# A change to a kernel

A Trainium2 kernel in raw Bass. Each change is traced through the code before it is run; then its result is given, and at the end why.

## The inputs

From the reference program:

~~~python
kernel_name = 'mk_xattn_seq_d4_seqx_r4_c736e4'
~~~

The reference program's inputs, by name, type and shape:

~~~text
x: float32 [8, 512, 256]
ctx_1024: float32 [8, 512, 256]
mask_SxS_fc0: float32 [512, 512]
L0_xattn_ln1_g: float32 [256]
L0_xattn_ln1_b: float32 [256]
L0_xattn_attn_qkv_w: float32 [768, 256]
L0_xattn_attn_qkv_b: float32 [768]
L0_xattn_attn_proj_w: float32 [256, 256]
L0_xattn_attn_proj_b: float32 [256]
L0_xattn_ln2_g: float32 [256]
L0_xattn_ln2_b: float32 [256]
L0_xattn_q_w: float32 [256, 256]
L0_xattn_q_b: float32 [256]
L0_xattn_k_w: float32 [256, 256]
L0_xattn_k_b: float32 [256]
L0_xattn_v_w: float32 [256, 256]
L0_xattn_v_b: float32 [256]
L0_xattn_ca_proj_w: float32 [256, 256]
L0_xattn_ca_proj_b: float32 [256]
L0_xattn_ln3_g: float32 [256]
L0_xattn_ln3_b: float32 [256]
L0_xattn_fc_w: float32 [1024, 256]
L0_xattn_fc_b: float32 [1024]
L0_xattn_proj_w: float32 [256, 1024]
L0_xattn_proj_b: float32 [256]
L1_xattn_Wq: float32 [256, 256]
L1_xattn_bq: float32 [256]
L1_xattn_Wk: float32 [256, 256]
L1_xattn_bk: float32 [256]
L1_xattn_Wv: float32 [256, 256]
L1_xattn_bv: float32 [256]
L1_xattn_Wo: float32 [256, 256]
L1_xattn_bo: float32 [256]
L1_xattn_ln_gamma: float32 [256]
L1_xattn_ln_beta: float32 [256]
L2_xattn_attn_ln_w: float32 [256]
L2_xattn_attn_ln_b: float32 [256]
L2_xattn_q_w: float32 [256, 256]
L2_xattn_q_b: float32 [256]
L2_xattn_k_w: float32 [256, 256]
L2_xattn_v_w: float32 [256, 256]
L2_xattn_v_b: float32 [256]
L2_xattn_o_w: float32 [256, 256]
L2_xattn_o_b: float32 [256]
L2_xattn_cross_ln_w: float32 [256]
L2_xattn_cross_ln_b: float32 [256]
L2_xattn_cq_w: float32 [256, 256]
L2_xattn_cq_b: float32 [256]
L2_xattn_ck_w: float32 [256, 256]
L2_xattn_cv_w: float32 [256, 256]
L2_xattn_cv_b: float32 [256]
L2_xattn_co_w: float32 [256, 256]
L2_xattn_co_b: float32 [256]
L2_xattn_mlp_ln_w: float32 [256]
L2_xattn_mlp_ln_b: float32 [256]
L2_xattn_fc1_w: float32 [1024, 256]
L2_xattn_fc1_b: float32 [1024]
L2_xattn_fc2_w: float32 [256, 1024]
L2_xattn_fc2_b: float32 [256]
L3_xattn_ln_g: float32 [256]
L3_xattn_ln_b: float32 [256]
L3_xattn_wq: float32 [256, 1024]
L3_xattn_bq: float32 [1024]
L3_xattn_wkv: float32 [256, 2048]
L3_xattn_bkv: float32 [2048]
L3_xattn_wo: float32 [1024, 256]
L3_xattn_bo: float32 [256]
~~~

## The kernel

This version passes the check below. Parts that the changes do not touch are left out, as marked.

~~~python
from contextlib import ExitStack
import numpy as np
import concourse.bass as bass
from concourse import mybir
F32 = mybir.dt.float32
F32R = mybir.dt.float32r
BF16 = mybir.dt.bfloat16
ALU = mybir.AluOpType
ACT = mybir.ActivationFunctionType
AX = mybir.AxisListType
P = 128
NB = 8
S = 512
E = 256
NT = S // P
NC = E // P
H = 16
HD = E // H
HS = 64
# ... lines 20 to 24 left out
ATTN = {SELF0: (False, True, False), CROSS0: (True, False, False), CROSS1: (True, False, False),
# ... lines 26 to 29 left out
UNITS = 2 * NB
G = 4
# ... lines 32 to 39 left out
N_COLS = 92
R_V, R_O = 0, 5
N_ROWS = 13
C_ID, C_MQ, C_MK = 0, P, 2 * P
BASE = 1
WCOLS = 4096
def program(nc, x_in, ctx_in, ctx_rows_in, masks_in, shapes_in, cols_in, rows_in, wts, out):
    es = ExitStack()
    with es:
# ... lines 49 to 57 left out
        stk = sb("stk", [P, 32, S], F32R)
        hi = sb("hi", [P, 2, S], F32R)
        lo = sb("lo", [P, 2, S], F32R)
# ... lines 61 to 65 left out
        hT = sb("hT", [P, NC, S])
        mrows = sb("mrows", [P, S])
        few = sb("few", [P, 2, 32])
        spread = nc.dram_tensor("spread", (2, 2 * G, S), F32, kind="Internal").ap()
# ... lines 70 to 113 left out
        LA = pb("LA")
        LB = pb("LB")
        LBt = LB[:, :].rearrange("p (t n) -> p t n", t=2)
# ... lines 117 to 137 left out
        la_full, la_free = sem("la_full"), sem("la_free")
        hi_done, wq_scaled = sem("hi_done"), sem("wq_scaled")
        stack_in = [[sem(f"stack_in{g}_{kind}") for kind in "kq"] for g in range(2)]
# ... lines 141 to 145 left out
        st_full, st_masked, ex_done = sem("st_full"), sem("st_masked"), sem("ex_done")
# ... lines 147 to 151 left out
        op_full, op_evac, x_done = sem("op_full"), sem("op_evac"), sem("x_done")
# ... lines 153 to 163 left out
        def wait(eng, s, v):
            if not isinstance(v, int) or v > 0:
                eng.wait_ge(s, v)
        QUANT_STEPS = 18
        JOINED = (CROSS0, SELF2, CROSS2)
        SCALED = {s: n + 1 for n, s in enumerate([*ATTN, SELF3])}
        def waits(eng, *pairs, apart=False):
            pairs = [(s, v if isinstance(v, int) else eng.to_reg(v)) for s, v in pairs]
            if apart and any(not isinstance(v, int) for _, v in pairs):
                eng.wait_ge(pool_ready, 1)
            for s, v in pairs:
                wait(eng, s, v)
# ... lines 176 to 178 left out
        def addmask_of(s):
            return ATTN[s][2]
        def xt(b, t, n=1):
            return X[:, bass.ds(NT * b + t, n), :]
        def wq(s, m):
            return W[s % 2][:, 512 * m:512 * m + 512].rearrange("p (c o) -> p c o", c=NC)
        def stages(u):
            return dict(a=u < UNITS - 2, m=-1 <= u < UNITS - 1, b=0 <= u < UNITS, tail=u >= 1, op=u >= 2)
        def run_slots(eng, s, slot):
            for u in range(0 if s in JOINED else -2, UNITS if s + 1 in JOINED else UNITS + 1):
                on = stages(u)
                if s in JOINED and u == 0:
                    on.update(tail=True, op=True)
                if s + 1 in JOINED and u >= UNITS - 2:
                    on.update(a=True, m=True)
                slot(u, u % 4, u // 2, (u // 2 + 1) // 2, on)
        def a_of(s, u, b):
            return (s + 1, b + 1 - NB) if isinstance(u, int) and u >= UNITS - 2 else (s, b + 1)
        def m_of(s, u):
# ... lines 198 to 204 stand in the diff
            names = [(name, c) for name in ("tc", "tx") for c in range(NC)] if bs < 0 else []
            if more:
                names += [("kq", n) for n in range(4)] + [("v", 0)]
            if turn:
                names += [(TURNS[r], 0)]
            if more:
                names += [("v", 1)]
            if turn:
                names += [(TURNS[r], 1)]
            return names + ([("o", 0)] if bs >= 1 else [])
        JOB_NO = {}
        for place in [(-1, R3 - 1)] + [(bs, r) for bs in range(NB + 1) for r in range(R3)]:
# ... lines 217 to 220 left out
        class Unit3:
            def __init__(self, bs, r, k=0):
                self.bs, self.r, self.k = bs, r, k
                self.b, self.v = bs + 2 * k, R3 * bs + r + 2 * R3 * k
                self.static = isinstance(k, int)
                self.on = 0 <= bs < NB
                self.more = (bs, r) in [(-1, R3 - 1)] or (self.on and R3 * bs + r + 1 < UNITS3)
                self.tail = R3 * bs + r >= 1
# ... lines 229 to 251 left out
        def _(sp):
            def load_weights(s):
                n = WCOLS if s in MLP_NO else WCOLS // 2
                sp.dma_start(W[s % 2][:, 0:n], wts[s]).then_inc(w_in[s], 16)
                if s in ATTN_NO:
                    r = R_V + ATTN_NO[s]
                    sp.dma_start(brow[:, s % 2, 0, :], rows_in[r:r + 1, :].broadcast_to([P, E])).then_inc(brow_in[s % 2], 16)
                load_output_bias(s)
            def load_output_bias(s):
                r = R_O + s
                sp.dma_start(brow[:, s % 2, 1, :], rows_in[r:r + 1, :].broadcast_to([P, E])).then_inc(brow_in[s % 2], 16)
            sp.dma_start(X[:, 0:NT, :], x_in[:, 0:NT, :]).then_inc(x_loaded, 16)
            sp.dma_start(cols[:, :], cols_in).then_inc(consts_in, 16)
            sp.dma_start(shp, shapes_in).then_inc(consts_in, 16)
            for h in range(2):
                sp.dma_start(cols3[HS * h:HS * h + HS, :], cols_in[h:P:2, C_Q3:C_Q3 + 16]).then_inc(cols3_in, 16)
            sp.dma_start(ident[:, :], shapes_in[:, C_ID:C_ID + P]).then_inc(consts_in, 16)
            load_weights(0)
            sp.dma_start(X[:, NT:NB * NT, :], x_in[:, NT:NB * NT, :]).then_inc(x_loaded, 16)
            def load_ctx(b, par):
                sp.dma_start(ctxT[:, par, :, :], ctx_in[:, bass.ds(NC * b, NC), :]).then_inc(ctx_in_sem[par], 16)
            def attention(s):
                cross, causal, addmask = ATTN[s]
# ... lines 275 to 288 stand in the diff
                    if on["b"]:
# ... lines 290 to 311 stand in the diff
                    sp.dma_start(stk[lo_p:lo_p + 2, G * g:G * g + G, :].bitcast(F32),
                                 mrows[32 * g:32 * g + 2 * G, :]).then_inc(mrow_in[g], 16)
                def move(U, half, g, GBu):
                    waits(sp, (ov_evac, 2 * U + g + 1),
                          (at_ready, BASE + U - 1),
                          (op_full, BASE + 2 * GBu))
                    sp.dma_start(raw[64 * g:64 * g + 64, half, :], ovs[0:P:2, g, :]).then_inc(ov_moved[g], 16)
                    sp.dma_start(few[64 * g:64 * g + 64, half, :], ovs[1:P:32, g, :].rearrange("h (c n) -> h c n", n=32)).then_inc(ov_moved[g], 16)
                def spread_rows(U, half):
                    sp.wait_ge(recip_done, U + 1)
                    sp.dma_start(spread[half].rearrange("h (c n) -> (h c) n", n=32), few[:, half, :]).then_inc(spread_out, 16)
                def widen(U, half):
                    waits(sp, (spread_out, 16 * (U + 1)), (at_ready, BASE + U))
                    rows = spread[half].rearrange("h (a n) -> h a n", a=1).broadcast_to([2 * G, HD, S])
                    sp.dma_start(sums[:, half, :], rows).then_inc(spread_in, 16)
                if cross and s not in JOINED:
                    load_ctx(0, 0)
                    load_ctx(1, 1)
                def with_stack1(u, c, b, p, on):
                    slot(u, c, b, p, dict(on, stack1=on["m"]))
                run_slots(sp, s, with_stack1)
            def layer3(s):
                for part in (2, 3):
                    sp.dma_start(W[0][:, 2048 * (part - 2):2048 * (part - 1)],
                                 wts[s][:, 2048 * part:2048 * part + 2048]).then_inc(w3_late, 16)
                def load_ctx_rows(b):
                    sp.dma_start(XH[:, :, :], ctx_rows_in[:, bass.ds(NT * b, NT), :]).then_inc(ctx_rows_loaded, 16)
                def slot(u):
                    if u.r == 0 and u.norm_next:
                        turned = JOB_NO[-1, R3 - 1, ("tx", 1)] if u.bs == 0 else JOB_NO[u.bs - 1, 2, ("tx", 1)] + 64 * u.k
                        sp.wait_ge(job3_full, turned + 1)
                        load_ctx_rows(u.b + 1)
                    if u.r == R3 - 1 and u.out:
                        sp.wait_ge(job3_free, job3(u, "o") + 1)
                        sp.dma_start(out[:, bass.ds(NT * (u.b - 1), NT), :], xt(u.b - 1, 0, NT)).then_inc(stored, 16)
                    if u.bs == NB:
                        for t in range(NT):
                            sp.wait_ge(job3_free, JOB_NO[NB, t, ("o", 0)] + 1)
                            sp.dma_start(out[:, NT * (NB - 1) + t:NT * (NB - 1) + t + 1, :], xt(NB - 1, t)).then_inc(stored, 16)
                load_ctx_rows(0)
                run_slots3(sp, slot)
                sp.wait_ge(stored, 16 * (NB - 1 + NT))
            def load_next(s):
                wait(sp, x_done, NB * s)
                if s + 1 < SELF3:
                    load_weights(s + 1)
                elif s + 1 == SELF3:
                    sp.dma_start(qk3_raw[:, :], wts[SELF3][:, 0:WCOLS]).then_inc(w_in[SELF3], 16)
                    load_output_bias(SELF3)
                if s == CROSS1:
                    sp.dma_start(mask_q, masks_in[:, 0:NT, :]).then_inc(masks_loaded, 16)
                    sp.dma_start(mask_k, masks_in[:, NT:2 * NT, :]).then_inc(masks_loaded, 16)
# ... lines 364 to 366 left out
            sp.wait_ge(pool_ready, 1)
            for s in range(8):
                if s not in JOINED:
                    wait(sp, x_done, NB * s)
# ... lines 371 to 377 left out
        def _(pe):
            def mm(o, l, r, start=True, stop=True):
                return nc.tensor.matmul(o, l, r, start=start, stop=stop)
            def transpose_x(s, b, c, bank):
                if c == 0:
                    pe.wait_ge(xh_ready, NB * s + b + 1)
                return turn_tiles(c, bank)
# ... lines 385 to 388 left out
            def attention(s):
                n = ATTN_NO[s]
                def slot(u, c, b, p, on):
                    half, par = c % 2, c // 2
                    U, GB = UNITS * n + u, NB * n + b
                    GB1 = NB * n + b + 1
                    sa, ba = a_of(s, u, b)
                    if on["a"]:
                        cross_a = ATTN[sa][0]
                        source = ctxT[:, 1 - par] if cross_a else hT
                    se, _ = end_of(s, u, b)
                    if isinstance(u, int) and u == UNITS - 2 and on["a"]:
                        weights_ready(s + 1)
                    turned = 2 * U + (2 if on["b"] else 0) + (1 if on["m"] else 0)
                    for i in range(8):
                        g = i // 4
                        if on["m"] and i % 4 == 0:
                            for kind in range(2):
                                pe.wait_ge(stack_in[g][kind], 48 * (U + 2))
                        if on["b"] and i % 4 == 0:
                            pe.wait_ge(mrow_in[g], 16 * (U + 1))
                        for j in range(4):
                            if j % 2 == 0:
                                for jj in (j, j + 1):
                                    if on["m"]:
                                        max_tile(ATTN[m_of(s, u)][1], U + 1, 1 - half, i, jj)
                                    if on["b"]:
                                        score_tile(U, half, i, jj)
                            at = (i, j)
                            if j == (3 if ATTN[s][1] else 1) and on["b"] and i > 0:
                                values(ATTN[s][1], U, half, par, i - 1)
                            causal_e = ATTN[s - 1 if isinstance(u, int) and u == 0 and s in JOINED else s][1]
                            if at == (0, 3 if causal_e else 1) and on["tail"]:
# ... lines 422 to 447 stand in the diff
                    if c == 0:
                        job(GBj, k)
                    last = mm(LA[:, :], w[:, c, P * half:P * half + P], source[:, c, :], c == 0, c == NC - 1)
                    if c == NC - 1:
                        last.then_inc(la_full, 1)
                def project_values(GBj, w, source, j, t):
                    if t == 0:
                        job(GBj, J_V + j)
                    tok = slice(P * (2 * j + t), P * (2 * j + t) + P)
                    for c in range(NC):
                        last = mm(LAt[:, t, :], source[:, c, tok], w[:, c, :], c == 0, c == NC - 1)
                    if t == 1:
                        last.then_inc(la_full, 1)
                def max_tile(causal, U, half, i, qt):
                    step = 4 * i + qt
                    at, bank = 32 * U + step, MAXB[step % 3]
                    wait(pe, mx_red, at - (1 if step < 2 else 2))
                    lo_p, k_n = 64 * half, P * (qt + 1) if causal else S
                    q = stk[lo_p:lo_p + 3 * HD, i, P * qt:P * qt + P]
                    mm(bank[:, 0:k_n], q, stk[lo_p:lo_p + 3 * HD, 8 + i, 0:k_n]).then_inc(mx_full, 1)
                def score_tile(U, half, i, h):
                    _, causal, addmask = ATTN[s]
                    at, head, kt = 32 * U + 4 * i + h, G * (i // 4) + h, i % 4
                    wait(pe, ex_done, at - 1)
                    lo_p, q0 = 64 * half, P * kt if causal else 0
                    k = stk[lo_p:lo_p + ROWS, 8 + head, P * kt:P * kt + P]
                    last = mm(ST[h % 2][:, q0:S], k, stk[lo_p:lo_p + ROWS, head, q0:S], True,
# ... lines 475 to 478 left out
                    last.then_inc(st_full, 1)
                def values(causal, U, half, vpar, i):
                    g, kt = i // 4, i % 4
                    if kt == 0:
                        wait(pe, ov_evac, 2 * U + g)
                    pe.wait_ge(*((cleared, 8 * U + i + 1) if causal else (ex_done, 4 * (8 * U + i + 1))))
                    q0 = P * kt if causal else 0
                    for h in range(G):
# ... lines 487 to 489 left out
                def turn_max(U, half, g, ops):
                    pe.wait_ge(max_split, 2 * U + g + 1)
                    wait(pe, mt_evac, 2 * U + g)
                    wait(pe, op_evac, BASE + ops)
# ... lines 494 to 496 left out
                def project_out(so, GBo, j, t, turned):
                    if t == 0:
                        pe.wait_ge(at_ready, BASE + 2 * (GBo + 1))
                        wait(pe, mt_evac, turned)
                        wait(pe, op_evac, BASE + 2 * GBo + j)
# ... lines 502 to 504 left out
                    if t == 1:
                        last.then_inc(op_full, 1)
                run_slots(pe, s, slot)
            def mlp(s):
# ... lines 509 to 511 left out
                def turn(b):
                    MB = NB * m + b
                    for c, bank in enumerate((LA, LB)):
                        wait(pe, ml_evac, 2 * (MB - 1) + c + 1)
                        transpose_x(s, b, c, bank).then_inc(ml_full, 1)
                def batch(b, more):
                    MB = NB * m + b
                    pe.wait_ge(ml_evac, 2 * (MB + 1))
                    for f in range(NF):
                        wait(pe, gelu_done, NF * MB + f - 3)
# ... lines 522 to 527 left out
                    for j in range(2):
                        wait(pe, pr_evac, 2 * (MB - 1) + j + 1)
# ... lines 530 to 539 left out
            def layer3(s):
# ... lines 541 to 580 left out
                def scores(u, t):
                    pair, qt, T = t // NT, t % NT, u.step(t)
                    k_n, tok = P * (qt + 1), slice(P * qt, P * qt + P)
                    for h in range(2):
                        if not u.static or T >= 2:
                            pe.wait_ge(ex3_done, 2 * T - 3 + h)
                        rows = slice(HS * h, HS * h + HS)
                        q, k = (QK[rows, u.r % 2, pair, kind, :] for kind in (1, 0))
                        mm(S3[h][t % 2][:, 0:k_n], q[:, tok], k[:, 0:k_n]).then_inc(sc3_full, 1)
                def turn(u, t):
                    qt, T = t % NT, u.step(t)
                    for h in range(2):
                        pe.wait_ge(nm3_done, 2 * T + h + 1)
                        wait(pe, tp3_evac[h], T)
# ... lines 595 to 598 left out
                def values(u, pair):
# ... lines 600 to 602 left out
                    wait(pe, at3_done, Q)
# ... lines 604 to 609 left out
                def free_bank(n):
                    wait(pe, job3_free, n)
                def project(u, n):
                    free_bank(job3(u, "kq", n))
                    kind, bl = n % 2, 2 * ((u.r + 1) % R3) + n // 2
                    even = (u.bs + (u.r + 1) // R3) % 2
                    w, source = ((w_k, cT3[even]), (w_q, hT3[even]))[kind]
                    for c in range(NC):
                        last = mm(JOB3[:, :], w[:, c, P * bl:P * bl + P], source[:, c, :], c == 0, c == NC - 1)
                    last.then_inc(job3_full, 1)
                def project_values(u, j):
                    free_bank(job3(u, "v", j))
                    rv, even = (u.r + 1) % R3, (u.bs + (u.r + 1) // R3) % 2
                    for t in range(2):
                        tok = slice(P * (2 * j + t), P * (2 * j + t) + P)
                        for c in range(NC):
                            last = mm(JOB3t[:, t, :], cT3[even][:, c, tok], w_v[:, c, E * rv:E * rv + E], c == 0, c == NC - 1)
                    last.then_inc(job3_full, 1)
                def turn_batch(u, name, c, N):
                    if c == 0:
                        pe.wait_ge(xh_ready, N + 1)
# ... lines 631 to 654 left out
            for s in range(8):
                if s not in JOINED:
                    wait(pe, x_done, NB * s)
                    pe.wait_ge(w_in[s], 16)
                if s in ATTN:
                    if s == CROSS1:
                        pe.wait_ge(quant, 4)
                        pe.wait_ge(ones_set, 1)
                        mm(LA[:, 0:4], ones, qabs[:, :]).then_inc(quant_pe, 1)
                        pe.wait_ge(quant, QUANT_STEPS)
                    if s not in JOINED:
# ... lines 666 to 674 left out
        def _(act):
# ... lines 676 to 678 left out
            def attention(s):
                cross, causal, addmask = ATTN[s]
                n = ATTN_NO[s]
                def slot(u, c, b, p, on):
                    half, U, GB1 = c % 2, UNITS * n + u, NB * n + b + 1
                    sa, _ = a_of(s, u, b)
                    for i in range(8):
                        for h in range(G):
                            if on["b"]:
                                exp_tile(u, U, i, h)
                            at = (i, h)
                            causal_e = ATTN[s - 1 if isinstance(u, int) and u == 0 and s in JOINED else s][1]
                            if at == ((1, 0) if causal_e else (0, 2)) and on["tail"]:
# ... lines 692 to 707 stand in the diff
                        wait(act, stack_in[g][kind], 48 * (U + 2))
                    at = (C_K, C_Q)[kind] + 2 * ATTN_NO[sa] + half
                    nc.scalar.activation(hi[:, kind, :], LA[:, :], ACT.Identity, bias=cols[:, at:at + 1]).then_inc(hi_done, 1)
                def product_out(U, g):
                    act.wait_ge(pv_done, 8 * U + 4 * (g + 1))
                    wait(act, ov_moved[g], 32 * U)
                    nc.scalar.activation(ovs[:, g, :], OUT[:, :], ACT.Copy).then_inc(ov_evac, 1)
                def exp_tile(u, U, i, h):
                    at, q0 = 32 * U + 4 * i + h, P * (i % 4) if causal else 0
                    if h == 0:
                        wait(act, pv_done, 8 * U + i - 1)
                    if addmask and h not in MASKED_BY_PE:
                        act.wait_ge(st_masked, 8 * u + i + 1)
                    else:
                        act.wait_ge(st_full, at + 1)
                    nc.scalar.activation(Pr[:, i % 2, h, q0:S], ST[h % 2][:, q0:S], ACT.Exp).then_inc(ex_done, 1)
                def rows_out(U, g):
                    act.wait_ge(mt_full, 2 * U + g + 1)
                    wait(act, mrow_in[g], 16 * U)
                    nc.scalar.activation(mrows[32 * g:32 * g + 2 * G, :], LB[0:2 * G, :], ACT.Copy).then_inc(mt_evac, 1)
                run_slots(act, s, slot)
            def mlp(s):
                m = MLP_NO[s]
                def turned(b):
                    for c, bank in enumerate((LA, LB)):
                        act.wait_ge(ml_full, 2 * (NB * m + b) + c + 1)
                        nc.scalar.activation(hT[:, c, :], bank[:, :], ACT.Identity, **scale_shift(s, c)).then_inc(ml_evac, 1)
# ... lines 735 to 747 left out
            def layer3(s):
# ... lines 749 to 777 left out
                def projected(u, n):
                    act.wait_ge(job3_full, job3(u, "kq", n) + 1)
                    kind, bl = n % 2, 2 * ((u.r + 1) % R3) + n // 2
# ... lines 781 to 783 left out
                def turned_out(u, t):
                    pair, qt, T = t // NT, t % NT, u.step(t)
                    act.wait_ge(tp3_full, 2 * T + 1)
                    if qt == 0:
                        wait(act, pv3_done, 2 * u.v + pair - 1)
# ... lines 789 to 802 left out
            for s in range(8):
                if s not in JOINED:
                    wait(act, x_done, NB * s)
                if s in ATTN:
# ... lines 807 to 812 left out
        def _(dve):
            def statistics(N, rows, t):
                if t == 0:
                    wait(dve, ln_mv, NT * N)
                nc.vector.bn_stats(st6[:, t, :], rows).then_inc(ln_stats, 1)
            def combine(N):
                waits(dve, (xh_ready, N), apart=True)
                for t in range(NT):
                    waits(dve, (ln_stats, NT * N + t + 1), apart=True)
                    nc.vector.bn_aggr(mv[:, t, :], st6[:, t, :]).then_inc(ln_mv, 1)
            def layer_norm(N, tile):
                for t in range(NT):
                    statistics(N, tile(t), t)
                combine(N)
            def layer_norm_x(N, b):
                layer_norm(N, lambda t: xt(b, t))
            def add_to_x(b, j, bank, done):
                nc.vector.tensor_tensor(xt(b, 2 * j, 2), bank, xt(b, 2 * j, 2), ALU.add).then_inc(done, 1)
            def attention(s):
                cross, causal, addmask = ATTN[s]
                n = ATTN_NO[s]
                def slot(u, c, b, p, on):
                    half, par = c % 2, c // 2
# ... lines 836 to 842 stand in the diff
                            wait(dve, max_split, 2 * (U + 1) - 3 + i // 4)
                        for j in range(4):
                            if on["m"]:
                                max_tile(m_of(s, u), U + 1, 1 - half, i, j)
# ... lines 847 to 867 stand in the diff
                    waits(dve, (mx_full, at + 1), apart=addmask or causal)
                    bank, m = MAXB[(4 * i + qt) % 3], mx[:, half, i // 4, qt, i % 4:i % 4 + 1]
                    if addmask:
                        nc.vector.tensor_tensor_reduce(bank[:, :], bank[:, :], mask_q[:, qt, :], 1.0, -3.0e38,
                                                       ALU.add, ALU.max, m).then_inc(mx_red, 1)
                    elif causal:
                        k_n = P * (qt + 1)
                        nc.vector.tensor_tensor_reduce(bank[:, 0:k_n], bank[:, 0:k_n], later0[:, S - k_n:S], 1.0, -3.0e38,
                                                       ALU.add, ALU.max, m).then_inc(mx_red, 1)
                    else:
                        nc.vector.tensor_reduce(m, bank[:, :], AX.X, ALU.max).then_inc(mx_red, 1)
                def add_mask(u, U, i, h):
                    at = 32 * U + 4 * i + h
                    dve.wait_ge(st_full, at + 1)
# ... lines 882 to 887 left out
                def low_part(sa, U, half, kind):
                    dve.wait_ge(hi_done, 2 * (U + 2) + kind + 1)
                    at = (C_K, C_Q)[kind] + 2 * ATTN_NO[sa] + half
                    nc.vector.scalar_tensor_tensor(lo[:, kind, :], LA[:, :], cols[:, at:at + 1], hi[:, kind, :].bitcast(F32),
                                                   ALU.add, ALU.subtract).then_inc(la_free, 1)
                def values_out(sa, GBj, vpar, j):
                    dve.wait_ge(la_full, JOBS * GBj + J_V + j + 1)
                    to = Vh[:, vpar, 2 * j:2 * j + 2, :, :].rearrange("p t h (d two) -> p t h d two", two=2)[:, :, :, :, 0]
                    bias = brow[:, sa % 2, 0:1, :].rearrange("p t (h d) -> p t h d", h=H).broadcast_to([P, 2, H, HD])
                    nc.vector.tensor_tensor(to, LAt[:, :, :].rearrange("p t (h d) -> p t h d", h=H), bias, ALU.add).then_inc(la_free, 1)
# ... lines 898 to 921 left out
            def quantize():
# ... lines 923 to 929 left out
                nc.vector.tensor_scalar(gam, LA[:, 0:4], 1.0 / (E * E), None, ALU.mult).then_inc(quant, 1)
# ... lines 931 to 946 left out
            def layer3(s):
# ... lines 948 to 980 left out
                def smallest(u, t):
                    qt, T = t % NT, u.step(t)
                    k_n = P * (qt + 1)
                    for h in range(2):
                        waits(dve, (sc3_full, 2 * T + h + 1), apart=True)
# ... lines 986 to 992 left out
                def turned_out(u, t):
                    pair, qt, T = t // NT, t % NT, u.step(t)
                    dve.wait_ge(tp3_full, 2 * T + 2)
                    if qt == 0:
                        wait(dve, pv3_done, 2 * u.v + pair - 1)
# ... lines 998 to 1000 left out
                def values_out(u, j):
                    if j == 0 and u.on:
                        wait(dve, pv3_done, 2 * u.v)
                    dve.wait_ge(job3_full, job3(u, "v", j) + 1)
                    nc.vector.tensor_copy(V3[:, (u.r + 1) % 2, 2 * j:2 * j + 2, :], JOB3t[:, :, :]).then_inc(job3_free, 1)
# ... lines 1006 to 1026 left out
            for n, done in enumerate((op_full, op_evac, at_ready)):
                nc.vector.memset(qst[:, n:n + 1], 0.0).then_inc(done, BASE)
# ... lines 1029 to 1045 left out
            for s in range(8):
                if s not in JOINED:
                    wait(dve, x_done, NB * s)
# ... lines 1049 to 1060 left out
        def _(pool):
            def layer_norm(N, rows, turned=None, turned_at=0):
                rows_scale(N)
                rows_centre(N, rows, turned, turned_at)
                rows_times(N)
            def rows_scale(N):
                waits(pool, (ln_mv, NT * (N + 1)),
                      (xh_ready, N), apart=True)
                nc.gpsimd.tensor_scalar(rstd[:, 0, :], mv[:, :, 1], EPS, None, ALU.add).then_inc(ln_pool, 1)
                pool.wait_ge(ln_pool, 3 * N + 1)
                nc.gpsimd.tensor_tensor(rstd[:, 1, :], rstd[:, 0, :], mhalf[:, :], ALU.pow).then_inc(ln_pool, 1)
            def rows_centre(N, rows, turned=None, turned_at=0):
                pool.wait_ge(ln_pool, 3 * N + 2)
                if turned is not None:
                    wait(pool, turned, turned_at)
                nc.gpsimd.tensor_tensor(XH[:, :, :], rows, mv[:, :, 0:1].broadcast_to([P, NT, E]),
                                        ALU.subtract).then_inc(ln_pool, 1)
            def rows_times(N):
                pool.wait_ge(ln_pool, 3 * N + 3)
                nc.gpsimd.tensor_tensor(XH[:, :, :], XH[:, :, :], rstd[:, 1, :].rearrange("p (t a) -> p t a", a=1).broadcast_to([P, NT, E]),
                                        ALU.mult).then_inc(xh_ready, 1)
            def add_bias(s, b):
                bias = brow[:, s % 2, 1:2, :].broadcast_to([P, NT, E])
                nc.gpsimd.tensor_tensor(xt(b, 0, NT), xt(b, 0, NT), bias, ALU.add).then_inc(x_done, 1)
            def split_max(half, g, hi_sem, lo_sem, at):
                nc.gpsimd.tensor_copy(mhl[:, half, g, :, 0:G], mx[:, half, g, :, :]).then_inc(hi_sem, 1)
                pool.wait_ge(hi_sem, at + 1)
                nc.gpsimd.tensor_tensor(mhl[:, half, g, :, G:2 * G], mx[:, half, g, :, :],
                                        mhl[:, half, g, :, 0:G].bitcast(F32), ALU.subtract).then_inc(lo_sem, 1)
            def attention(s):
                n = ATTN_NO[s]
                causal = ATTN[s][1]
# ... lines 1093 to 1125 stand in the diff
                    add_bias(*end_of(s, u, b))
                def clear(U, i):
                    waits(pool, (ex_done, 4 * (8 * U + i + 1)), apart=True)
                    q0 = P * (i % 4)
                    tile = Pr[:, i % 2, :, q0:q0 + P]
                    nc.gpsimd.affine_select(tile, tile, [[0, G], [1, P]], ALU.is_ge, 0.0, 0, -1).then_inc(cleared, 1)
                def maxima(U, half, g):
                    waits(pool, (mx_red, 32 * U + 16 * (g + 1)),
                          (mt_full, 2 * (U - 2) + g + 1), apart=True)
                    split_max(half, g, max_hi, max_split, 2 * U + g)
                run_slots(pool, s, slot)
            def mlp(s):
                m = MLP_NO[s]
                def batch(b, more):
                    if more:
                        layer_norm(NB * s + b + 1, xt(b + 1, 0, NT), ml_full, 2 * (NB * m + b + 1))
                    pool.wait_ge(pr_evac, 2 * (NB * m + b + 1))
                    add_bias(s, b)
                layer_norm(NB * s, xt(0, 0, NT))
# ... lines 1145 to 1148 left out
            def layer3(s):
                def slot(u):
                    for t in range(STEPS3):
                        if t >= 1 and u.on:
                            normalize(u, t - 1)
                        if t == 0 and u.tail:
# ... lines 1155 to 1159 left out
                def normalize(u, t):
                    qt, T = t % NT, u.step(t)
                    k_n = P * (qt + 1)
                    waits(pool, (inv3_done, T + 1), apart=True)
# ... lines 1164 to 1166 left out
                def norm_part(u, t):
                    N = norm3(u.b + 1, u.r - 1)
# ... lines 1169 to 1177 left out
                def add_bias(b):
                    bias = brow[:, s % 2, 1:2, :].broadcast_to([P, NT, E])
                    nc.gpsimd.tensor_tensor(xt(b, 0, NT), xt(b, 0, NT), bias, ALU.add).then_inc(xb3_done, 1)
# ... lines 1181 to 1188 left out
            for half in range(2):
                lo_p = 64 * half + 32
                pool.wait_ge(pool_init, half + 1)
                nc.gpsimd.memset(stk[lo_p:lo_p + 32, 8:16, :].bitcast(F32), -1.0).then_inc(pool_init, 1)
# ... lines 1193 to 1196 left out
            nc.gpsimd.tensor_scalar(cols[:, C_Q:C_Q + 10], cols[:, C_Q:C_Q + 10], HD ** -0.5, None, ALU.mult).then_inc(pool_init, 1)
# ... lines 1198 to 1203 left out
            for s in range(8):
                if s not in JOINED:
                    wait(pool, x_done, NB * s)
# ... lines 1207 to 1235 left out
def kernel(**inputs):
# ... lines 1237 to 1241 left out
    weights, cols, rows = [None] * 8, np.zeros((P, N_COLS), np.float32), np.zeros((N_ROWS, E), np.float32)
# ... lines 1243 to 1293 left out
~~~

## The check

Each version is built for the chip and then run in the instruction-level simulator with its race detector on. The run must end, and the outputs must be finite and agree with the reference within bounds. A version can fail by a data race, a semaphore race, a deadlock, NaN or inf, wrong values, a read of memory that it has not written, or a refusal by the build. The simulator fills memory that was never written with NaN and refuses most reads of bytes that still belong to an earlier tile.

## Change 1, to the kernel above

~~~diff
--- before.py
+++ after.py
@@ -198,7 +198,15 @@
             return s + 1 if isinstance(u, int) and u == UNITS - 1 else s
         def end_of(s, u, b):
             return (s - 1, NB - 1) if isinstance(u, int) and u == 0 else (s, b - 1)
-        J_T, J_K, J_Q, J_V, JOBS = 0, (2, 6), (3, 7), 4, 8
+        J_T, J_K, J_Q, J_V, JOBS = 0, (2, 4), (3, 5), 6, 8
+        def norm_of(s, u):
+            if u == -2:
+                return s, 0
+            if u % 2 and (u + 1 < UNITS - 2 or s + 1 in JOINED and u < UNITS):
+                return a_of(s, u + 1, (u + 1) // 2)
+            return None
+        def sums_of(s, u):
+            return u >= 3 or u == 1 and s in JOINED
         TURNS = {1: "tc", 2: "tx"}
         def jobs_of(bs, r):
             more, turn = R3 * bs + r + 1 < UNITS3, r in TURNS and 0 <= bs < NB - 1
@@ -275,14 +283,11 @@
                 n = ATTN_NO[s]
                 def slot(u, c, b, p, on):
                     half, U, GB = c % 2, UNITS * n + u, NB * n + b
-                    if isinstance(u, int) and u == 1:
+                    if u == 2:
                         load_next(s)
-                    loads_ctx = not isinstance(u, int) or 2 <= u < UNITS - 2
-                    if cross and half == 0 and loads_ctx:
-                        sp.wait_ge(la_full, JOBS * (GB - 1) + J_K[1] + 1)
-                        load_ctx(b + 1, 1 - c // 2)
                     if on["stack1"]:
-                        stack(U + 1, 1 - half, 1, GB + half)
+                        for kind in range(2):
+                            stack(U + 1, 1 - half, 1, GB + half, kind)
                     if on["tail"]:
                         move(U - 1, 1 - half, 1, GB - 1 + half)
                         spread_rows(U - 1, 1 - half)
@@ -290,22 +295,26 @@
                         max_rows(U, half, 1)
                     if on["tail"]:
                         widen(U - 1, 1 - half)
+                    if cross and half == 0 and 0 <= b < NB - 2:
+                        sp.wait_ge(la_full, JOBS * (GB + 1))
+                        load_ctx(b + 2, c // 2)
+                    if on["a"]:
+                        stack(U + 2, half, 0, GB + 1, 0)
+                    if on["b"]:
+                        move(U, half, 0, GB)
+                    if on["a"]:
+                        stack(U + 2, half, 0, GB + 1, 1)
                     if on["m"]:
                         max_rows(U + 1, 1 - half, 0)
-                    if on["a"]:
-                        stack(U + 2, half, 0, GB + 1)
-                    if on["b"]:
-                        move(U, half, 0, GB)
-                def stack(U, half, g, GBj):
-                    free = (st_full, 32 * (U - 2) + 16 * (g + 1))
-                    for kind, parts in ((0, (hi, lo, hi)), (1, (hi, hi, lo))):
-                        parts_in = (la_free, JOBS * GBj + (J_K, J_Q)[kind][half] + 1)
-                        waits(sp, *([free, parts_in] if kind == 0 else [parts_in]))
-                        at = (8 if kind == 0 else 0) + G * g
-                        for r, part in enumerate(parts):
-                            lo_p = 64 * half + HD * r
-                            sp.dma_start(stk[lo_p:lo_p + HD, at:at + G, :].bitcast(F32),
-                                         part[64 * g:64 * g + 64, kind, :].bitcast(F32)).then_inc(stack_in[g][kind], 16)
+                def stack(U, half, g, GBj, kind):
+                    if kind == 0:
+                        wait(sp, st_full, 32 * (U - 2) + 16 * (g + 1))
+                    sp.wait_ge(la_free, JOBS * GBj + (J_K, J_Q)[kind][half] + 1)
+                    at = (8 if kind == 0 else 0) + G * g
+                    for r, part in enumerate(((hi, lo, hi), (hi, hi, lo))[kind]):
+                        lo_p = 64 * half + HD * r
+                        sp.dma_start(stk[lo_p:lo_p + HD, at:at + G, :].bitcast(F32),
+                                     part[64 * g:64 * g + 64, kind, :].bitcast(F32)).then_inc(stack_in[g][kind], 16)
                 def max_rows(U, half, g):
                     sp.wait_ge(mt_evac, 2 * U + g + 1)
                     lo_p = 64 * half + 3 * HD
@@ -422,26 +431,26 @@
                                 values(causal_e, U - 1, 1 - half, par if half else 1 - par, 7)
                             if at == (2, 0) and on["b"]:
                                 turn_max(U, half, 1, 2 * (GB - 1 + half))
-                            if at == (4, 2) and on["m"]:
+                            if at == (5, 2) and on["m"]:
                                 turn_max(U + 1, 1 - half, 0, 2 * (GB - 1 + half))
                             if half == 0 and on["op"] and at in ((6, 2), (6, 3)):
                                 project_out(se, GB - 1, 0, j - 2, turned)
                             if half == 0 and on["op"] and at in ((7, 2), (7, 3)):
                                 project_out(se, GB - 1, 1, j - 2, turned)
                             if on["a"]:
-                                if half == 0 and at in ((2, 3), (3, 3)):
-                                    job(GB1, J_T + i - 2)
-                                    transpose_x(sa, ba, i - 2, LA).then_inc(la_full, 1)
-                                if at in (((4, 2), (4, 3)) if half == 0 else ((2, 2), (3, 2))):
-                                    c = at[1] - 2 if half == 0 else i - 2
-                                    if cross_a and c == 0:
+                                if half == 0 and at in ((0, 2), (1, 2)):
+                                    job(GB1, J_T + i)
+                                    transpose_x(sa, ba, i, LA).then_inc(la_full, 1)
+                                k_at = 2 if half == 0 else 0
+                                if at in ((k_at, 2), (k_at + 1, 2)):
+                                    if cross_a and i == k_at:
                                         pa = p if sa == s else 0
                                         pe.wait_ge(ctx_in_sem[1 - par], 16 * (4 * CROSS_NO[sa] + pa + 1))
-                                    project(GB1, J_K[half], wq(sa, 1), half, source, c)
-                                if at in (((5, 2), (5, 3)) if half == 0 else ((4, 3), (5, 2))):
-                                    project(GB1, J_Q[half], wq(sa, 0), half, hT, i - 4 if half else j - 2)
-                                if half == 1 and at in ((0, 2), (0, 3), (1, 2), (1, 3)):
-                                    project_values(GB1, wq(sa, 2), source, i, j - 2)
+                                    project(GB1, J_K[half], wq(sa, 1), half, source, i - k_at)
+                                if at in ((k_at + 2, 2), (k_at + 3, 2)):
+                                    project(GB1, J_Q[half], wq(sa, 0), half, hT, i - k_at - 2)
+                                if half == 1 and i >= 4 and j == 2:
+                                    project_values(GB1, wq(sa, 2), source, (i - 4) // 2, i % 2)
                 def job(GBj, k):
                     wait(pe, la_free, JOBS * GBj + k)
                 def project(GBj, k, w, half, source, c):
@@ -692,16 +701,16 @@
                                 product_out(U - 1, 1)
                             if at == (2, 1) and on["b"]:
                                 rows_out(U, 1)
-                            if at == (4, 3) and on["m"]:
+                            if at == (5, 3) and on["m"]:
                                 rows_out(U + 1, 0)
                             if at == ((5, 0) if causal else (4, 2)) and on["b"]:
                                 product_out(U, 0)
-                            if half == 0 and at in ((3, 0), (4, 0)) and on["a"]:
-                                c = i - 3
+                            if half == 0 and at in ((1, 0), (2, 0)) and on["a"]:
+                                c = i - 1
                                 act.wait_ge(la_full, JOBS * GB1 + J_T + c + 1)
                                 nc.scalar.activation(hT[:, c, :], LA[:, :], ACT.Identity, **scale_shift(sa, c)).then_inc(la_free, 1)
-                            if at in (((5, 1), (6, 1)) if half == 0 else ((3, 3), (5, 3))) and on["a"]:
-                                high_part(sa, U, GB1, half, i - 5 if half == 0 else (i - 3) // 2)
+                            if at in (((4, 0), (6, 0)) if half == 0 else ((2, 1), (4, 0))) and on["a"]:
+                                high_part(sa, U, GB1, half, (i - 4) // 2 if half == 0 else (i - 2) // 2)
                 def high_part(sa, U, GBj, half, kind):
                     act.wait_ge(la_full, JOBS * GBj + (J_K, J_Q)[kind][half] + 1)
                     for g in range(2):
@@ -836,7 +845,8 @@
                     U, GB = UNITS * n + u, NB * n + b
                     sa, ba = a_of(s, u, b)
                     se, be = end_of(s, u, b)
-                    if isinstance(u, int) and u == UNITS - 2 and on["a"]:
+                    norm = norm_of(s, u)
+                    if u == UNITS - 2 and on["a"]:
                         prepare(s + 1)
                     for i in range(8):
                         if on["m"] and i % 4 == 0:
@@ -847,21 +857,28 @@
                             if on["b"] and addmask and j not in MASKED_BY_PE:
                                 add_mask(u, U, i, j)
                             at = (i, j)
-                            if i == 0 and half == 0 and on["a"]:
-                                if j == 0 and sa > 0:
-                                    wait(dve, x_done, NB * (sa - 1) + ba + 1)
-                                statistics(NB * sa + ba, xt(ba, j), j)
-                            if at == (1, 0) and half == 0 and on["a"]:
-                                combine(NB * sa + ba)
+                            if i == 0 and norm is not None:
+                                sn, bn = norm
+                                if j == 0 and sn > 0:
+                                    wait(dve, x_done, NB * (sn - 1) + bn + 1)
+                                statistics(NB * sn + bn, xt(bn, j), j)
+                            if at == (1, 0) and norm is not None:
+                                combine(NB * sn + bn)
                             if at == (1, 3) and on["tail"]:
                                 invert(U, 1 - half)
-                            if at in (((5, 2), (6, 2)) if half == 0 else ((4, 0), (6, 0))) and on["a"]:
-                                low_part(sa, U, half, i - 5 if half == 0 else (i - 4) // 2)
-                            if at in ((7, 0), (7, 3)) and half == 0 and on["op"]:
-                                dve.wait_ge(op_full, BASE + 2 * (GB - 1) + (1 if j == 0 else 2))
-                                add_to_x(be, 0 if j == 0 else 1, LBt, op_evac)
-                            if at in ((1, 1), (2, 1)) and half == 1 and on["a"]:
-                                values_out(sa, GB + 1, 1 - par, i - 1)
+                            if at in (((4, 1), (6, 1)) if half == 0 else ((2, 2), (4, 1))) and on["a"]:
+                                low_part(sa, U, half, (i - 4) // 2 if half == 0 else (i - 2) // 2)
+                            if half == 0 and on["op"] and at == (7, 1):
+                                output_sum(se, be, GB, 0)
+                            if half == 0 and on["op"] and at == (7, 3) and u == UNITS:
+                                output_sum(se, be, GB, 1)
+                            if half == 1 and at == (0, 1) and sums_of(s, u):
+                                output_sum(*end_of(s, u - 1, b), GB, 1)
+                            if at in ((6, 0), (7, 3)) and half == 1 and on["a"]:
+                                values_out(sa, GB + 1, 1 - par, i - 6)
+                def output_sum(se, be, GB, part):
+                    dve.wait_ge(op_full, BASE + 2 * (GB - 1) + part + 1)
+                    add_to_x(be, part, LBt, op_evac)
                 def max_tile(sm, U, half, i, qt):
                     _, causal, addmask = ATTN[sm]
                     at = 32 * U + 4 * i + qt
@@ -1093,33 +1110,43 @@
                 def slot(u, c, b, p, on):
                     half = c % 2
                     U, GB = UNITS * n + u, NB * n + b
-                    first = isinstance(u, int) and u == 0
-                    if on["tail"] and ATTN[s - 1 if first else s][1]:
+                    norm = norm_of(s, u)
+                    if norm is not None:
+                        N, rows = NB * norm[0] + norm[1], xt(norm[1], 0, NT)
+                    clears = causal and on["b"]
+                    if on["tail"] and ATTN[s - 1 if u == 0 else s][1]:
                         clear(U - 1, 7)
                     if on["b"]:
                         maxima(U, half, 1)
-                    if causal and on["b"]:
+                    if clears:
                         clear(U, 0)
-                    if half == 0 and on["a"]:
-                        sa, ba = a_of(s, u, b)
-                        layer_norm(NB * sa + ba, xt(ba, 0, NT), la_full, JOBS * GB + 2)
-                    if causal and half == 1 and (not isinstance(u, int) or u >= 3):
-                        biased(u - 1, b, GB)
-                    if causal and on["b"]:
-                        for i in (1, 2, 3):
-                            clear(U, i)
+                    if norm is not None:
+                        rows_scale(N)
+                    if clears:
+                        clear(U, 1)
+                    if norm is not None:
+                        rows_centre(N, rows, la_full, JOBS * (GB + u % 2) + 2)
+                    if clears:
+                        clear(U, 2)
+                    if norm is not None:
+                        rows_times(N)
+                    if clears:
+                        clear(U, 3)
                     if on["m"]:
                         maxima(U + 1, 1 - half, 0)
-                    if causal and on["b"]:
+                    if clears:
                         clear(U, 4)
                     if on["tail"]:
                         pool.wait_ge(spread_in, 16 * U)
                         nc.gpsimd.tensor_tensor(raw[:, 1 - half, :], raw[:, 1 - half, :], sums[:, 1 - half, :],
                                                 ALU.mult).then_inc(at_ready, 1)
-                    if causal and on["b"]:
-                        for i in (5, 6):
-                            clear(U, i)
-                    if half == 0 and on["op"] and not causal:
+                    if clears:
+                        clear(U, 5)
+                    if half == 1 and sums_of(s, u):
+                        biased(u - 1, b, GB)
+                    if clears:
+                        clear(U, 6)
+                    if u == UNITS:
                         biased(u, b, GB)
                 def biased(u, b, GB):
                     pool.wait_ge(op_evac, BASE + 2 * GB)
~~~

### Trace

**Step 1. Hunks in order.**
- Job table: `J_K, J_Q, J_V` renumbered; `norm_of` and `sums_of` added.
- SP: `load_next` at `u == 2`; context loads `b + 2`; `stack` split by kind; `move(U, half, 0, GB)` placed between the two kinds; `max_rows(U + 1, ...)` last. Touches stk, raw, few, ctxT, stack_in, ov_moved.
- PE: jobs on bank LA at new places; `turn_max` for m at (5,2), bank LB.
- ACT: `rows_out` at (5,3), hT copies at (1,0),(2,0), `high_part` moved.
- DVE: statistics one slot earlier; `low_part`, `values_out` moved; the second output sum goes to the next odd slot.
- Pool: the norm is split among the clears in odd slots; `biased` goes to odd slots, or to `u == UNITS`.

**Step 2. Does LA job order match the numbers?** Even slot: T at (0,2),(1,2) = 0,1; K at (2,2),(3,2) = 2; Q at (4,2),(5,2) = 3. Odd slot: K = 4, Q = 5, values at i = 4..7 = 6,7. `GB1` is the same for u = 2k and 2k+1, so the eight jobs run in number order. Each starts with `wait(pe, la_free, JOBS * GBj + k)`. The frees are two by ACT, four by `low_part`, two by `values_out`: eight.

**Step 3. Can the LA chain block?** Even: ACT frees T0 at (1,0), after PE (0,2); PE takes T1 at (1,2). ACT frees T1 at (2,0), PE starts K at (2,2). ACT (4,0) and DVE (4,1) free K before PE Q at (4,2); ACT (6,0) and DVE (6,1) free Q. Odd: K ends at (1,2), ACT (2,1), DVE (2,2), PE Q at (2,2). DVE runs `max_tile(2,2)` first, but PE issued max tiles (2,2),(2,3) and the scores earlier in that iteration. Q ends at (3,2), is freed at (4,0)/(4,1), and values start at (4,2). V0 is full at (5,2) and freed at (6,0); V1 starts at (6,2), is full at (7,2) and freed at (7,3), `i - 6` giving 0 and 1. No cycle.

**Step 4. Are Vh writes ordered before values reads now that V is last?** Formerly later jobs in the same slot waited for them. At u = 2, the T job at (0,2) waits `la_free` >= 8·GB1, before the first `values` at (1,1) or (1,3). At u = 14 without a joined successor there is no job. There PE tile (0,3) waits `mx_red` >= 32(U+1)+1, incremented by a DVE reduction issued after `values_out` of slot 13 on a queue the Trainium skill (PSUM page) calls strict FIFO. Slot 14 has m, so the wait is present. The opposite hazard, V overwriting batch b-1, is closed by `la_full`: the PSUM page says matmuls complete in program order.

**Step 5. Norm indices.** Fresh stage: u = -2 gives batch 0, u = -1 gives `a_of(s, 0, 0)` = batch 1, u = 1 batch 2, u = 11 batch 7; without a joined successor u = 13 gives None. Joined successor: u = 13 gives (s+1,0), u = 15 (s+1,1), and the next stage starts u = 1 with batch 2. Every N occurs once.
XH reuse: at u = -1 the wait is 8·NB·n+2, the T jobs of batch 0 in slot -2. At u = 15 it is 8(NB·n+8)+2, slot 14's. At u = -2 it is the previous batch, or skipped for n = 0. PE's `xh_ready` then closes the read.
For s = 0 no `x_done` wait applies and batch 1 is read at u = -1; `statistics` has no `x_loaded` wait, so that wait lies in left-out DVE lines. This cannot be settled from print.

**Step 6. Output sums.** Slot u = 2: project part 0 is full at (6,3), DVE sums at (7,1), PE part 1 at (7,2) waits `op_evac` BASE+2(GB-1)+1, which that sum gives. The second part is summed at u = 3 (0,1), waiting BASE+2GB. `end_of(s, u - 1, b)` gives b-1. Joined u = 1 gives (s-1, 7); u = 16 does both. PE's odd (2,0) `turn_max` asks BASE+2GB, met by DVE (0,1) before it, so LB is not overwritten early. `project_out` waits `mt_evac` >= `turned`, and ACT's (5,3) copy precedes (6,2).

**Step 7. `biased` and x_done.** Odd slots wait BASE+2GB, given at (0,1); u = 16 waits BASE+2(NB·n+8). All eight batches are counted, in order. Norm (s+1,1) at u = 15 needs NB·s+2, i.e. batch 1, biased at u = 5. Norm (s,7) at u = 11 needs s-1's batch 7, biased at joined u = 1.

**Step 8. Does `load_next` at u = 2 overwrite W or brow in use?** It waits `x_done` >= NB·s. In a joined stage that is reached in Pool's slot 1, after the final projection and bias read of s-1. At u = 1 the SP would have waited on that same slot while Pool's `spread_in` still needed SP; at u = 2 those DMAs are already issued.

**Step 9. Is the SP order deadlocking?** In even slots `move(U, half, 0, GB)` waits `op_full` BASE+2GB, reached at PE (7,3). Behind it stand `stack` kind 1 and `max_rows(U + 1, ..., 0)`, both first needed in slot U+1. PE (7,3) itself needs `at_ready` from Pool, fed by `widen`, which SP issued earlier, and DVE (7,1). ACT `product_out(U, 0)` needs moves of U-1 only. It advances.

**Step 10. stack_in, hi and lo.** `stack(U + 2, ...)` waits `la_free` from `low_part`, after `hi_done`, after ACT's `stack_in[g][kind]` >= 48(U+2) for both g. No increment of unit U+2 can meet an earlier wait, and hi/lo are no longer read. ACT's odd (2,1) wait needs the g = 1 DMAs that SP issues first in that slot. The `st_full` wait stands only with kind 0, but kind 1 follows it on SP and the condition is already met.

**Step 11. ctxT.** b = 0..5 loads batches 2..7 into `c // 2` = b % 2. Batch b+1 reads `1 - par`, so the target was last read by batch b, all of whose jobs are below 8(GB+1). `la_full` waits for exactly that, values included. Four loads per parity agree with `4 * CROSS_NO[sa] + pa + 1`. A joined cross's first two loads are in left-out lines.

**Step 12. hT.** ACT rewrites it after `la_full` of T, later in PE order than Q and V of the previous batch; K waits `la_free` +2, so both chunks are written.

**Step 13. Weighing.** No printed line fails. The riskiest new access is the Vh read at u = 14, closed by `wait(pe, mx_red, at - (1 if step < 2 else 2))`. Residual doubt: the unprinted x_loaded wait and `prepare`. A pass is forecast.

Verdict before the run: it passes the check (chance of passing: 77 in 100).

### Result

The version passed the check. It also gave the right result on a Trainium2 chip.

## Why change 1 passed

A near version deadlocked:

~~~text
DeadlockException: Deadlock detected!
simulate(): machine quiescent with 53 timeline(s) still parked — deadlock:
  core 0 I-26923: parked on SemWait { wait: SyncWait { sync_type: semaphore, id: 132, ant_name: Some("stack_in1_k"), wait_mode: sem_ge_imm, wait_value: Some(912), wait_reg: None }, receive_overhead_ns: 8 }
  core 0 I-36789: parked on SemWait { wait: SyncWait { sync_type: semaphore, id: 150, ant_name: Some("ov_moved1"), wait_mode: sem_ge_imm, wait_value: Some(544), wait_reg: None }, receive_overhead_ns: 7 }
[cut]
~~~

From that version to this one:

~~~diff
--- before.py
+++ after.py
@@ -284,5 +284,5 @@
                 def slot(u, c, b, p, on):
                     half, U, GB = c % 2, UNITS * n + u, NB * n + b
-                    if isinstance(u, int) and u == 1:
+                    if u == 2:
                         load_next(s)
                     if on["stack1"]:
~~~

The easiest place to break was the joined stage boundary. This change sends the previous stage's last bias through `if half == 1 and sums_of(s, u):`, where `u == 1 and s in JOINED` is true. Pool's slot 1 therefore supplies the last `x_done` that `wait(sp, x_done, NB * s)` in `load_next` needs. Before that bias, Pool executes `pool.wait_ge(spread_in, 16 * U)`, which needs the `move`, `spread_rows` and `widen` that SP issues later in its own slot 1. `if u == 2:` keeps it right: SP issues them first and waits afterwards.

The near version has `u == 1` there, so SP parks at the head of slot 1. The message fits U = 17, that is n = 1, u = 1. 912 = 48 × 19 is the wait for `stack(U + 1, 1 - half, 1, ...)`, and 544 = 32 × 17 counts `move(U - 1, ..., 1)`; SP issues both after `load_next`. The parked readers are likely PE or ACT for the first, and DVE's unprinted `invert` for the second. SP's own wait is cut from the message, so the cycle is read from the code.

Before the change, a non-causal joined stage gave that bias in slot 0, so `u == 1` was safe there.

The trace in hindsight. The forecast was right. Step 8 decided it: it compares u = 1 with u = 2 and names the `spread_in` dependence, which the near run then shows as a deadlock. Step 13 ranks the Vh read at u = 14 as the riskiest access and leaves the `load_next` order out, although step 8 had closed it. Step 5 (the unprinted `x_loaded` wait), step 11 (the first context loads of a joined cross stage) and step 13 (`prepare`) rested on left-out lines. The pass settles these for the checker; the chip run shows a right result.

To carry over. When a change moves the increment that ends a stage to a later slot, check each queue that waits for it: whatever the incrementing engine needs first from that queue must be issued ahead of the wait.
